# A change to a kernel

A Trainium2 kernel in Tile for eight cores. Each change is traced through the code before it is run; then its result is given, and at the end why.

## The inputs

From the reference program:

~~~python
kernel_name = 'mk_seq_postln_d1_jaxref_r8_9f6494'
_drawn_inputs = setup_float32
def setup_float32(seed: int=0):
    np.random.seed(seed)
    _w = jnp.asarray
    def _L0_attn_setup():
        import jax, jax.numpy as jnp
        import numpy as np
        import math
        DIM = 128
        NUM_HEADS = 16
        HEAD_DIM = DIM // NUM_HEADS
        BATCH = 4
        SEQ = 512
        def _feature_map(x, R):
            x = x / math.sqrt(HEAD_DIM)
            proj = jnp.einsum('bhnd,dm->bhnm', x, R)
            sq_norm = jnp.sum(x * x, axis=-1, keepdims=True)
            return jnp.exp(proj - 0.5 * sq_norm)
        key = jax.random.key(0)
        ks = jax.random.split(key, 10)
        s = 1.0 / math.sqrt(DIM)
        return {'x': jax.random.normal(ks[0], (BATCH, SEQ, DIM), dtype=jnp.float32), 'Wq': jax.random.normal(ks[1], (DIM, DIM), dtype=jnp.float32) * s, 'bq': jax.random.normal(ks[2], (DIM,), dtype=jnp.float32) * 0.01, 'Wk': jax.random.normal(ks[3], (DIM, DIM), dtype=jnp.float32) * s, 'bk': jax.random.normal(ks[4], (DIM,), dtype=jnp.float32) * 0.01, 'Wv': jax.random.normal(ks[5], (DIM, DIM), dtype=jnp.float32) * s, 'bv': jax.random.normal(ks[6], (DIM,), dtype=jnp.float32) * 0.01, 'Wo': jax.random.normal(ks[7], (DIM, DIM), dtype=jnp.float32) * s, 'bo': jax.random.normal(ks[8], (DIM,), dtype=jnp.float32) * 0.01, 'R': jax.random.normal(ks[9], (HEAD_DIM, HEAD_DIM), dtype=jnp.float32) * 0.4}
    _L0_attn_in = _L0_attn_setup()
    def _L0_ffn_setup():
        import jax, jax.numpy as jnp
        import numpy as np
        E, H, I, K = (8, 128, 256, 2)
        B, S = (4, 256)
        key = jax.random.key(0)
        k1, k2, k3, k4 = jax.random.split(key, 4)
        x = jax.random.normal(k1, (B, S, H), dtype=jnp.float32)
        router_w = jax.random.uniform(k2, (E, H), dtype=jnp.float32, minval=-1.0, maxval=1.0) / np.sqrt(H).astype(np.float32)
        w13 = jax.random.normal(k3, (E, H, 2 * I), dtype=jnp.float32) * 0.02
        w2 = jax.random.normal(k4, (E, I, H), dtype=jnp.float32) * 0.02
        return {'x': x, 'router_w': router_w, 'w13': w13, 'w2': w2}
    _L0_ffn_in = _L0_ffn_setup()
    _d = {'L0_attn_x': _L0_attn_in['x'], 'L0_attn_Wq': _L0_attn_in['Wq'], 'L0_attn_bq': _L0_attn_in['bq'], 'L0_attn_Wk': _L0_attn_in['Wk'], 'L0_attn_bk': _L0_attn_in['bk'], 'L0_attn_Wv': _L0_attn_in['Wv'], 'L0_attn_bv': _L0_attn_in['bv'], 'L0_attn_Wo': _L0_attn_in['Wo'], 'L0_attn_bo': _L0_attn_in['bo'], 'L0_attn_R': _L0_attn_in['R'], 'L0_ffn_router_w': _L0_ffn_in['router_w'], 'L0_ffn_w13': _L0_ffn_in['w13'], 'L0_ffn_w2': _L0_ffn_in['w2']}
    _x0 = _d['L0_attn_x']
    _d['L0_attn_x'] = jax.random.normal(jax.random.fold_in(jax.random.key(0), 1), (32, 256, 128), dtype=_x0.dtype)
    del _x0
    return _d
def setup_float32(seed=0):
    import zlib
    import numpy as np
    out = dict(_drawn_inputs(seed))
    spreads = {}
    factors = {'L0_attn_bq': 8.0,
     'L0_attn_bk': 8.0,
     'L0_attn_bo': 8.0,
     'L0_ffn_router_w': 8.0,
     'L0_ffn_w13': 8.0,
     'L0_ffn_w2': 8.0}
    for name, (base, spread) in spreads.items():
        noise = np.random.default_rng([zlib.crc32(name.encode()), seed]).standard_normal(out[name].shape)
        drawn = base * np.exp(spread * noise) if base else spread * noise
        out[name] = jnp.asarray(drawn.astype(out[name].dtype))
    for name, factor in factors.items():
        out[name] = (out[name] * factor).astype(out[name].dtype)
    return out
def setup_inputs():
    return {k: jnp.asarray(v).astype(jnp.bfloat16) for k, v in setup_float32(0).items()}
~~~

## The kernel

This version passes the check below.

~~~python
import concourse.bass as bass
from concourse import mybir
from concourse.libnrt import (
    PhysicalAddress,
    get_dma_mask_from_physical,
    logical_to_physical_core_id,
)
F32 = mybir.dt.float32
BF16 = mybir.dt.bfloat16
F16 = mybir.dt.float16
ACT = mybir.ActivationFunctionType
ALU = mybir.AluOpType
AX = mybir.AxisListType
P = 128
NCORES = 8
E = 8
NB = 4
BT = 256
def input_shard_spec():
    return {"L0_attn_x": (("core_a", "core_b", "hbm"), None, None)}
def kernel(tc, ins, outs):
    nc = tc.nc
    groups = [list(range(NCORES))]
    with (
        tc.sbuf_pool(name="const", bufs=1) as const,
        tc.sbuf_pool(name="work", bufs=2) as work,
        tc.sbuf_pool(name="moe", bufs=4) as moe,
        tc.tile_pool(name="dram", bufs=NB, space=bass.MemoryType.DRAM) as dram,
        tc.psum_pool(name="ps", bufs=6) as psum,
        tc.psum_pool(name="psy", bufs=2) as psumy,
    ):
        gath = const.tile([P, NCORES, 8, P], BF16, name="gath")
        with tc.collective(replica_groups=groups, shared_outs=[gath[:]], sems=NB) as cc:
            body(tc, nc, ins, outs[0], const, work, moe, dram, psum, psumy, gath, cc)
def body(tc, nc, ins, out, const, work, moe, dram, psum, psumy, gath, cc):
    x = ins["L0_attn_x"]
    ob = const.tile([P, 8, P], BF16, name="ob")
    ones = const.tile([P, P], BF16, name="ones")
    nc.gpsimd.memset(ones[:], 1.0)
    ident = const.tile([P, P], BF16, name="ident")
    nc.gpsimd.affine_select(
        out=ident[:], in_=ones[:], pattern=[[-1, P]], base=0, channel_multiplier=1,
        compare_op=ALU.is_equal, fill=0.0,
    )
    mask = const.tile([P, 16, 8], F16, name="mask")
    nc.gpsimd.affine_select(
        out=mask[:], in_=ones[:].rearrange("p (a b) -> p a b", b=8), pattern=[[-8, 16], [0, 8]],
        base=0, channel_multiplier=1, compare_op=ALU.is_ge, fill=0.0,
    )
    nc.gpsimd.affine_select(
        out=mask[:], in_=mask[:], pattern=[[8, 16], [0, 8]],
        base=7, channel_multiplier=-1, compare_op=ALU.is_ge, fill=0.0,
    )
    mhalf = const.tile([P, 4], F32, name="mhalf")
    nc.gpsimd.memset(mhalf[:], -0.5)
    xt = const.tile([P, NB, 2, P], BF16, name="xt")
    wraw = const.tile([P, 4, P], BF16, name="wraw")
    rsb = const.tile([P, 8], BF16, name="rsb")
    bqk = const.tile([P, 2], BF16, name="bqk")
    brow = const.tile([1, 2, 2, P], BF16, name="brow")
    rwraw = const.tile([E, P], BF16, name="rwraw")
    w13 = const.tile([P, E, 512], BF16, name="w13")
    w2 = const.tile([P, E, 2, P], BF16, name="w2")
    nc.sync.dma_start(out=xt[:, 0], in_=x[0].rearrange("(p j) d -> p j d", j=2))
    for i, k in enumerate(["Wq", "Wk", "Wv", "Wo"]):
        nc.scalar.dma_start(out=wraw[:, i, :], in_=ins["L0_attn_" + k][:, :])
    nc.sync.dma_start(out=rsb[:], in_=ins["L0_attn_R"][:, :].partition_broadcast(16))
    nc.sync.dma_start(out=bqk[:, 0:1], in_=ins["L0_attn_bq"][:].unsqueeze(1))
    nc.sync.dma_start(out=bqk[:, 1:2], in_=ins["L0_attn_bk"][:].unsqueeze(1))
    nc.sync.dma_start(out=xt[:, 1:4], in_=x[1:4].rearrange("b (p j) d -> p b j d", j=2))
    for i, k in enumerate(["bv", "bo"]):
        nc.scalar.dma_start(
            out=brow[0:1, i], in_=ins["L0_attn_" + k][:].partition_broadcast(2).unsqueeze(0)
        )
    nc.scalar.dma_start(out=rwraw[:], in_=ins["L0_ffn_router_w"][:, :])
    for e in range(0, E, 2):
        nc.sync.dma_start(
            out=w13[:, e : e + 2], in_=ins["L0_ffn_w13"][e : e + 2].rearrange("e h i -> h e i")
        )
    for e in range(0, E, 4):
        nc.sync.dma_start(
            out=w2[:, e : e + 4],
            in_=ins["L0_ffn_w2"][e : e + 4].rearrange("e (b p) h -> p e b h", p=P),
        )
    id16 = const.tile([P, P], F16, name="id16")
    nc.vector.tensor_copy(id16[:], ident[:])
    ob16 = const.tile([P, 16], F16, name="ob16")
    nc.vector.tensor_copy(ob16[:].unsqueeze(2), mask[:, :, 0:1])
    negm = const.tile([P, P], F16, name="negm")
    nc.vector.tensor_scalar(
        out=negm[:].rearrange("p (a b) -> p a b", b=8), in0=mask[:], scalar1=-0.0625, scalar2=None, op0=ALU.mult
    )
    rblk = const.tile([P, P], F16, name="rblk")
    rs = const.tile([P, 8], F32, name="rs")
    nc.vector.tensor_scalar(
        out=rs[:], in0=rsb[:], scalar1=float(8.0 ** -0.5), scalar2=None, op0=ALU.mult
    )
    nc.vector.tensor_tensor(
        out=rblk[:].rearrange("p (a b) -> p a b", b=8), in0=mask[:],
        in1=rs[:].unsqueeze(1).to_broadcast([P, 16, 8]), op=ALU.mult,
    )
    wT = const.tile([P, 4, P], BF16, name="wT")
    rwT = const.tile([P, E], BF16, name="rwT")
    xT = const.tile([P, NB, 2, P], BF16, name="xT")
    qp = const.tile([P, NB, 2, P], BF16, name="qp")
    kvb = const.tile([P, NB, P], F16, name="kvb")
    x1T = const.tile([P, NB, 2, P], F16, name="x1T")
    wbc = const.tile([P, NB, E, BT], F16, name="wbc")
    st = {}
    def mm(o, l, r, start, stop):
        nc.tensor.matmul(o, lhsT=l, rhs=r, start=start, stop=stop, skip_group_check=True)
    def flat(ap):
        return ap.rearrange("p t n -> p (t n)")
    def s_xT(b):
        ps = psum.tile([P, 2, P], BF16, name="ps_x", tag="mm")
        for t in range(2):
            nc.tensor.transpose(ps[:, t, :], xt[:, b, t, :], ident[:])
        nc.vector.tensor_copy(xT[:, b], ps[:])
        if b == 0:
            ps = psum.tile([P, 4, P], BF16, name="ps_w", tag="mm")
            for i in range(4):
                nc.tensor.transpose(ps[:, i, :], wraw[:, i, :], ident[:])
            nc.vector.tensor_copy(wT[:], ps[:])
    def s_qk(b):
        hat = work.tile([P, 2, BT], F16, name="hat")
        sq = work.tile([P, 2, BT], F16, name="sq")
        ps = psum.tile([P, 2, BT], F32, name="ps_q", tag="mm")
        for i in range(2):
            mm(ps[:, i], wT[:, i, :], flat(xT[:, b]), True, True)
        for i in range(2):
            nc.scalar.activation(out=hat[:, i], in_=ps[:, i], func=ACT.Identity, bias=bqk[:, i : i + 1])
        nc.vector.tensor_tensor(out=sq[:], in0=hat[:], in1=hat[:], op=ALU.mult)
        pv = psum.tile([P, 2, P], F32, name="ps_v", tag="mm")
        mm(flat(pv[:]), ones[0:1, :], flat(brow[0:1, 0]), True, False)
        for t in range(2):
            mm(pv[:, t], xT[:, b, t], wT[:, 2, :], False, t == 1)
        v = work.tile([P, 2, P], F16, name="v")
        nc.scalar.activation(out=v[:], in_=pv[:], func=ACT.Copy)
        st[b] = dict(hat=hat, sq=sq, v=v)
    def s_exp(b):
        hat, sq = st[b]["hat"], st[b]["sq"]
        ps = psum.tile([P, 2, P], F32, name="ps_k", tag="mm")
        for t in range(2):
            mm(ps[:, t], hat[:, 1, t * P : (t + 1) * P], rblk[:], t == 0, False)
            mm(ps[:, t], sq[:, 1, t * P : (t + 1) * P], negm[:], False, t == 1)
        kp = work.tile([P, 2, P], F16, name="kp")
        nc.scalar.activation(out=kp[:], in_=ps[:], func=ACT.Exp)
        ps = psum.tile([P, BT], F32, name="ps_a", tag="mm")
        mm(ps[:], rblk[:], hat[:, 0], True, False)
        mm(ps[:], negm[:], sq[:, 0], False, True)
        nc.scalar.activation(out=flat(qp[:, b]), in_=ps[:], func=ACT.Exp)
        st[b]["kp"] = kp
    def s_kv(b):
        pk = psum.tile([P, P], F32, name="ps_kv", tag="mm")
        for t in range(2):
            mm(pk[:], st[b]["kp"][:, t], st[b]["v"][:, t], t == 0, t == 1)
        pz = psum.tile([P, 2, 16], F32, name="ps_s", tag="mm")
        for t in range(2):
            mm(pz[:, t], qp[:, b, t], ob16[:], t == 0, t == 1)
        nc.vector.tensor_tensor(
            out=kvb[:, b], in0=pk[:], in1=mask[:].rearrange("p a b -> p (a b)"), op=ALU.mult
        )
        z = work.tile([P, 32], F32, name="z")
        nc.vector.tensor_scalar(out=z[:], in0=flat(pz[:]), scalar1=1e-8, scalar2=None, op0=ALU.add)
        nc.vector.reciprocal(z[:], z[:])
        st[b]["z"] = z
    def s_o(b):
        po = psum.tile([P, 2, P], F32, name="ps_o", tag="mm")
        for t in range(2):
            mm(po[:, t], qp[:, b, t], kvb[:, b], t == 0, t == 1)
        on = work.tile([P, 2, P], F16, name="on")
        nc.vector.tensor_tensor(
            out=on[:].rearrange("p t (h d) -> p (t h) d", d=8),
            in0=po[:].rearrange("p t (h d) -> p (t h) d", d=8),
            in1=st[b]["z"][:].unsqueeze(2).to_broadcast([P, 32, 8]),
            op=ALU.mult,
        )
        ps = psum.tile([P, 2, P], F16, name="ps_ot", tag="mm")
        for t in range(2):
            nc.tensor.transpose(ps[:, t], on[:, t], id16[:])
        onT = work.tile([P, 2, P], F16, name="onT")
        nc.scalar.activation(out=onT[:], in_=ps[:], func=ACT.Copy)
        st[b]["onT"] = onT
    def stats(ps):
        sta = work.tile([P, 2, 6], F32, name="sta")
        mv = work.tile([P, 2, 2], F32, name="mv")
        for t in range(2):
            nc.vector.bn_stats(sta[:, t], ps[:, t])
        for t in range(2):
            nc.vector.bn_aggr(mv[:, t], sta[:, t])
        ve = work.tile([P, 2], F32, name="ve")
        nc.gpsimd.tensor_scalar(
            out=ve[:].unsqueeze(2), in0=mv[:, :, 1:2], scalar1=1e-5, scalar2=None, op0=ALU.add
        )
        rstd = work.tile([P, 2], F32, name="rstd")
        nc.gpsimd.tensor_tensor(out=rstd[:], in0=ve[:], in1=mhalf[:, 0:2], op=ALU.pow)
        return mv, rstd
    def s_ln1(b):
        pr = psum.tile([P, 2, P], F32, name="ps_r", tag="mm")
        mm(flat(pr[:]), ones[0:1, :], flat(brow[0:1, 1]), True, False)
        for t in range(2):
            mm(pr[:, t], xT[:, b, t], ident[:], False, False)
        for t in range(2):
            mm(pr[:, t], st[b]["onT"][:, t], wT[:, 3, :], False, t == 1)
        x1 = work.tile([P, 2, P], F16, name="x1")
        mv, rstd = stats(pr)
        for t in range(2):
            nc.vector.tensor_scalar(
                out=x1[:, t], in0=pr[:, t], scalar1=mv[:, t, 0:1], scalar2=rstd[:, t : t + 1],
                op0=ALU.subtract, op1=ALU.mult,
            )
        ps = psum.tile([P, 2, P], F16, name="ps_xt", tag="mm")
        for t in range(2):
            nc.tensor.transpose(ps[:, t], x1[:, t], id16[:])
        nc.vector.tensor_copy(x1T[:, b], ps[:])
    def s_route(b):
        if b == 0:
            ps = psum.tile([P, E], BF16, name="ps_rw", tag="mm")
            nc.tensor.transpose(ps[:], rwraw[:], ident[0:E, 0:E])
            nc.vector.tensor_copy(rwT[:], ps[:])
        pl = psum.tile([P, 2, E], F32, name="ps_l", tag="mm")
        for t in range(2):
            mm(pl[:, t], x1T[:, b, t], rwT[:], t == 0, t == 1)
        lg = work.tile([P, 2, E], F32, name="lg")
        nc.vector.tensor_copy(lg[:], pl[:])
        m8 = work.tile([P, 2, 8], F32, name="m8")
        for t in range(2):
            nc.vector.max(m8[:, t], lg[:, t])
        sh = work.tile([P, 2, E], F32, name="sh")
        nc.vector.tensor_tensor(
            out=sh[:], in0=lg[:], in1=m8[:, :, 0:1].to_broadcast([P, 2, E]), op=ALU.subtract
        )
        th = work.tile([P, 2, E], F32, name="th")
        nc.scalar.activation(out=th[:], in_=sh[:], func=ACT.Tanh, scale=0.5)
        den = work.tile([P, 2, E], F32, name="den")
        nc.vector.tensor_scalar(
            out=den[:], in0=th[:], scalar1=-1.0, scalar2=1.0, op0=ALU.mult, op1=ALU.add
        )
        nc.vector.reciprocal(den[:], den[:])
        pe = work.tile([P, 2, E], F32, name="pe")
        nc.vector.scalar_tensor_tensor(
            out=pe[:], in0=th[:], scalar=1.0, in1=den[:], op0=ALU.add, op1=ALU.mult
        )
        pm = work.tile([P, 2, E], F32, name="pm")
        ws = work.tile([P, 2], F32, name="ws")
        zs = work.tile([P, 2], F32, name="zs")
        for t in range(2):
            nc.vector.scalar_tensor_tensor(
                out=pm[:, t], in0=lg[:, t], scalar=m8[:, t, 1:2], in1=pe[:, t],
                op0=ALU.is_ge, op1=ALU.mult, accum_out=ws[:, t : t + 1],
            )
        nc.vector.tensor_reduce(out=zs[:], in_=pe[:], op=ALU.add, axis=AX.X)
        nc.vector.scalar_tensor_tensor(
            out=ws[:], in0=zs[:], scalar=1e-6, in1=ws[:], op0=ALU.mult, op1=ALU.add
        )
        nc.vector.reciprocal(ws[:], ws[:])
        gate = work.tile([P, 2, E], F16, name="gate")
        nc.vector.tensor_tensor(
            out=gate[:], in0=pm[:], in1=ws[:].unsqueeze(2).to_broadcast([P, 2, E]), op=ALU.mult
        )
        st[b]["gate"] = gate
        if b == 0:
            return
        pg = psum.tile([E, 2, P], F16, name="ps_g", tag="mm")
        for t in range(2):
            nc.tensor.transpose(pg[:, t], gate[:, t], id16[:])
        gT = work.tile([E, BT], F16, name="gT")
        nc.scalar.activation(out=gT[:], in_=flat(pg[:]), func=ACT.Copy)
        gd = dram.tile([E, BT], F16, name="gd")
        nc.sync.dma_start(out=gd[:], in_=gT[:])
        nc.sync.dma_start(out=wbc[:, b], in_=gd[:].partition_broadcast(P))
    def m_gate(b, e):
        if e == 0:
            st[b]["py"] = psumy.tile([P, 2, P], F32, name="py")
            st[b]["sil"] = {}
            st[b]["xg"] = {}
        s = moe.tile([P, 2, BT], BF16, name="sil", bufs=10)
        ps = psum.tile([P, 2, BT], F32, name="ps_gate", tag="mm")
        for k in range(2):
            mm(ps[:, k], w13[:, e, k * P : (k + 1) * P], flat(x1T[:, b]), True, True)
        nc.scalar.activation(out=s[:], in_=ps[:], func=ACT.Silu)
        st[b]["sil"][e] = s
    def m_xg(b, e):
        xg = moe.tile([P, 2, BT], F16, name="xg")
        if b == 0:
            ps = psum.tile([P, 2, 2, P], F32, name="ps_wb", tag="mm")
            for k in range(2):
                for t in range(2):
                    mm(ps[:, k, t], st[b]["gate"][:, t, e + k : e + k + 1].to_broadcast([P, P]), id16[:], k + t == 0, k + t == 2)
            src = ps[:].rearrange("p k t n -> p k (t n)")
        else:
            src = wbc[:, b, e : e + 2]
        nc.vector.tensor_tensor(
            out=xg[:], in0=src, in1=flat(x1T[:, b]).unsqueeze(1).to_broadcast([P, 2, BT]), op=ALU.mult
        )
        st[b]["xg"][e] = xg[:, 0]
        st[b]["xg"][e + 1] = xg[:, 1]
    def m_up(b, e):
        py = st[b]["py"]
        if e % 2 == 0:
            m_xg(b, e)
        if e == 0:
            for t in range(2):
                mm(py[:, t], x1T[:, b, t], id16[:], t == 0, False)
        h = moe.tile([P, 2, BT], BF16, name="h")
        ps = psum.tile([P, 2, BT], F32, name="ps_up", tag="mm")
        for k in range(2):
            mm(ps[:, k], w13[:, e, 256 + k * P : 256 + (k + 1) * P], st[b]["xg"][e], True, True)
        nc.vector.tensor_tensor(out=h[:], in0=ps[:], in1=st[b]["sil"][e][:], op=ALU.mult)
        st[b]["h%d" % e] = h
    def m_down(b, e):
        py, h = st[b]["py"], st[b]["h%d" % e]
        for k in range(2):
            for t in range(2):
                mm(py[:, t], h[:, k, t * P : (t + 1) * P], w2[:, e, k], False, e == E - 1 and k == 1 and t == 1)
    def m_out(b):
        py = st[b]["py"]
        mv, rstd = stats(py)
        nb = work.tile([P, 2], F32, name="nb")
        nc.vector.scalar_tensor_tensor(
            out=nb[:], in0=mv[:, :, 0], scalar=-1.0, in1=rstd[:], op0=ALU.mult, op1=ALU.mult
        )
        for t in range(2):
            nc.scalar.activation(
                out=ob[:, 2 * b + t], in_=py[:, t], func=ACT.Identity,
                bias=nb[:, t : t + 1], scale=rstd[:, t : t + 1],
            )
        for arm in tc.SwitchCoreId([mybir.EngineType.Pool, mybir.EngineType.SP]):
            rank = arm.logical % NCORES
            base = arm.logical - rank
            phys = [
                logical_to_physical_core_id(base + r, arm.node_id_4, trn_type="TRN2")
                for r in range(NCORES)
            ]
            masks = [get_dma_mask_from_physical(phys[r], phys[0]) for r in range(1, NCORES)]
            if rank == 0:
                cc.wait_entry_barrier(synchronizes=[gath[:]])
                nc.sync.dma_start(
                    out=out[b].rearrange("(p j) d -> p j d", j=2), in_=ob[:, 2 * b : 2 * b + 2]
                )
                cc.wait_inc(cc.sems[b], sum(bin(m).count("1") for m in masks), acquire=[gath[:]])
                nc.sync.dma_start(
                    out=out[b + 4 :: 4].rearrange("r (p j) d -> p r (j d)", j=2),
                    in_=gath[:, 1:, 2 * b : 2 * b + 2].rearrange("p r j d -> p r (j d)"),
                )
            else:
                pa = PhysicalAddress.from_phys(phys[0], node_id=arm.node_id_4)
                cc.remote_dma(
                    gath[:, rank, 2 * b : 2 * b + 2],
                    ob[:, 2 * b : 2 * b + 2],
                    remote_sem=cc.sems[b],
                    pid=pa.pnc,
                    routing_id=pa.rid,
                    dma_engine_mask=masks[rank - 1],
                )
    stages = [s_xT, s_qk, s_exp, s_kv, s_o, s_ln1, s_route]
    NS = len(stages)
    glag, dlag = 4, 2
    def moe_step(b, e):
        if e < E:
            m_gate(b, e)
        if 0 <= e - glag < E:
            m_up(b, e - glag)
        if 0 <= e - glag - dlag < E:
            m_down(b, e - glag - dlag)
        if e - glag - dlag == E - 1:
            m_out(b)
    for k in range(NS + E * NB + glag + dlag + 1):
        for b in range(NB):
            s = k - 2 * b
            if 0 <= s < NS:
                stages[s](b)
        for b in range(NB):
            s = k - NS - E * b
            if 0 <= s < E + glag + dlag:
                moe_step(b, s)
~~~

## The check

Each version is built for the chip and then run in the instruction-level simulator with its race detector on. The run must end, and the outputs must be finite and agree with the reference within bounds. A version can fail by a data race, a semaphore race, a deadlock, NaN or inf, wrong values, a read of memory that it has not written, or a refusal by the build. The simulator fills memory that was never written with NaN and refuses most reads of bytes that still belong to an earlier tile. Tile gives a tile its slot at its first write; tiles of one tag take their slots in the order in which the code first writes them, while other ready work may be reordered; a deadlock over slots is found when the kernel is built.

## Change 1, to the kernel above

~~~diff
--- before.py
+++ after.py
@@ -16,6 +16,8 @@
 E = 8
 NB = 4
 BT = 256
+NH = 2
+HT = 512
 def input_shard_spec():
     return {"L0_attn_x": (("core_a", "core_b", "hbm"), None, None)}
 def kernel(tc, ins, outs):
@@ -35,6 +37,38 @@
 def body(tc, nc, ins, out, const, work, moe, dram, psum, psumy, gath, cc):
     x = ins["L0_attn_x"]
     ob = const.tile([P, 8, P], BF16, name="ob")
+    xt = const.tile([P, NB, 2, P], BF16, name="xt")
+    wraw = const.tile([P, 4, P], BF16, name="wraw")
+    rsb = const.tile([P, 8], BF16, name="rsb")
+    bqk = const.tile([P, 2], BF16, name="bqk")
+    brow = const.tile([1, 2, 4, P], BF16, name="brow")
+    rwraw = const.tile([E, P], BF16, name="rwraw")
+    w13 = const.tile([P, E, 512], BF16, name="w13")
+    w2 = const.tile([P, E, 2, P], BF16, name="w2")
+    def load_x(h):
+        nc.sync.dma_start(
+            out=xt[:, 2 * h : 2 * h + 2], in_=x[2 * h : 2 * h + 2].rearrange("b (p j) d -> p b j d", j=2)
+        )
+    WI = {"Wk": 0, "Wq": 1, "Wv": 2, "Wo": 3}
+    def load_w(k):
+        nc.sync.dma_start(out=wraw[:, WI[k], :], in_=ins["L0_attn_" + k][:, :])
+    load_x(0)
+    load_w("Wk")
+    load_w("Wq")
+    nc.sync.dma_start(out=bqk[:, 0:1], in_=ins["L0_attn_bk"][:].unsqueeze(1))
+    nc.sync.dma_start(out=bqk[:, 1:2], in_=ins["L0_attn_bq"][:].unsqueeze(1))
+    load_w("Wv")
+    load_x(1)
+    load_w("Wo")
+    for e in range(0, E, 2):
+        nc.sync.dma_start(
+            out=w13[:, e : e + 2], in_=ins["L0_ffn_w13"][e : e + 2].rearrange("e h i -> h e i")
+        )
+    for e in range(0, E, 4):
+        nc.sync.dma_start(
+            out=w2[:, e : e + 4],
+            in_=ins["L0_ffn_w2"][e : e + 4].rearrange("e (b p) h -> p e b h", p=P),
+        )
     ones = const.tile([P, P], BF16, name="ones")
     nc.gpsimd.memset(ones[:], 1.0)
     ident = const.tile([P, P], BF16, name="ident")
@@ -42,6 +76,12 @@
         out=ident[:], in_=ones[:], pattern=[[-1, P]], base=0, channel_multiplier=1,
         compare_op=ALU.is_equal, fill=0.0,
     )
+    nc.gpsimd.dma_start(out=rsb[:], in_=ins["L0_attn_R"][:, :].partition_broadcast(16))
+    for i, k in enumerate(["bv", "bo"]):
+        nc.gpsimd.dma_start(
+            out=brow[0:1, i], in_=ins["L0_attn_" + k][:].partition_broadcast(4).unsqueeze(0)
+        )
+    nc.gpsimd.dma_start(out=rwraw[:], in_=ins["L0_ffn_router_w"][:, :])
     mask = const.tile([P, 16, 8], F16, name="mask")
     nc.gpsimd.affine_select(
         out=mask[:], in_=ones[:].rearrange("p (a b) -> p a b", b=8), pattern=[[-8, 16], [0, 8]],
@@ -53,37 +93,12 @@
     )
     mhalf = const.tile([P, 4], F32, name="mhalf")
     nc.gpsimd.memset(mhalf[:], -0.5)
-    xt = const.tile([P, NB, 2, P], BF16, name="xt")
-    wraw = const.tile([P, 4, P], BF16, name="wraw")
-    rsb = const.tile([P, 8], BF16, name="rsb")
-    bqk = const.tile([P, 2], BF16, name="bqk")
-    brow = const.tile([1, 2, 2, P], BF16, name="brow")
-    rwraw = const.tile([E, P], BF16, name="rwraw")
-    w13 = const.tile([P, E, 512], BF16, name="w13")
-    w2 = const.tile([P, E, 2, P], BF16, name="w2")
-    nc.sync.dma_start(out=xt[:, 0], in_=x[0].rearrange("(p j) d -> p j d", j=2))
-    for i, k in enumerate(["Wq", "Wk", "Wv", "Wo"]):
-        nc.scalar.dma_start(out=wraw[:, i, :], in_=ins["L0_attn_" + k][:, :])
-    nc.sync.dma_start(out=rsb[:], in_=ins["L0_attn_R"][:, :].partition_broadcast(16))
-    nc.sync.dma_start(out=bqk[:, 0:1], in_=ins["L0_attn_bq"][:].unsqueeze(1))
-    nc.sync.dma_start(out=bqk[:, 1:2], in_=ins["L0_attn_bk"][:].unsqueeze(1))
-    nc.sync.dma_start(out=xt[:, 1:4], in_=x[1:4].rearrange("b (p j) d -> p b j d", j=2))
-    for i, k in enumerate(["bv", "bo"]):
-        nc.scalar.dma_start(
-            out=brow[0:1, i], in_=ins["L0_attn_" + k][:].partition_broadcast(2).unsqueeze(0)
-        )
-    nc.scalar.dma_start(out=rwraw[:], in_=ins["L0_ffn_router_w"][:, :])
-    for e in range(0, E, 2):
-        nc.sync.dma_start(
-            out=w13[:, e : e + 2], in_=ins["L0_ffn_w13"][e : e + 2].rearrange("e h i -> h e i")
-        )
-    for e in range(0, E, 4):
-        nc.sync.dma_start(
-            out=w2[:, e : e + 4],
-            in_=ins["L0_ffn_w2"][e : e + 4].rearrange("e (b p) h -> p e b h", p=P),
-        )
+    warm = const.tile([P, 1], F32, name="warm")
+    nc.scalar.activation(out=warm[:], in_=ones[:, 0:1], func=ACT.Exp)
     id16 = const.tile([P, P], F16, name="id16")
     nc.vector.tensor_copy(id16[:], ident[:])
+    idc = const.tile([P, P], BF16, name="idc")
+    nc.vector.tensor_scalar(out=idc[:], in0=ident[:], scalar1=-1.0 / P, scalar2=None, op0=ALU.add)
     ob16 = const.tile([P, 16], F16, name="ob16")
     nc.vector.tensor_copy(ob16[:].unsqueeze(2), mask[:, :, 0:1])
     negm = const.tile([P, P], F16, name="negm")
@@ -99,223 +114,247 @@
         out=rblk[:].rearrange("p (a b) -> p a b", b=8), in0=mask[:],
         in1=rs[:].unsqueeze(1).to_broadcast([P, 16, 8]), op=ALU.mult,
     )
-    wT = const.tile([P, 4, P], BF16, name="wT")
+    wT = const.tile([P, 3, P], BF16, name="wT")
+    woc = const.tile([P, P], F16, name="woc")
+    boc = const.tile([1, 4, P], F16, name="boc")
     rwT = const.tile([P, E], BF16, name="rwT")
-    xT = const.tile([P, NB, 2, P], BF16, name="xT")
-    qp = const.tile([P, NB, 2, P], BF16, name="qp")
+    xT = const.tile([P, NH, 4, P], BF16, name="xT")
+    qp = const.tile([P, NH, 4, P], BF16, name="qp")
     kvb = const.tile([P, NB, P], F16, name="kvb")
-    x1T = const.tile([P, NB, 2, P], F16, name="x1T")
-    wbc = const.tile([P, NB, E, BT], F16, name="wbc")
+    x1T = const.tile([P, NH, 4, P], F16, name="x1T")
+    wbc = const.tile([P, NH, E, HT], F16, name="wbc")
     st = {}
     def mm(o, l, r, start, stop):
         nc.tensor.matmul(o, lhsT=l, rhs=r, start=start, stop=stop, skip_group_check=True)
     def flat(ap):
         return ap.rearrange("p t n -> p (t n)")
-    def s_xT(b):
-        ps = psum.tile([P, 2, P], BF16, name="ps_x", tag="mm")
-        for t in range(2):
-            nc.tensor.transpose(ps[:, t, :], xt[:, b, t, :], ident[:])
-        nc.vector.tensor_copy(xT[:, b], ps[:])
-        if b == 0:
-            ps = psum.tile([P, 4, P], BF16, name="ps_w", tag="mm")
-            for i in range(4):
-                nc.tensor.transpose(ps[:, i, :], wraw[:, i, :], ident[:])
-            nc.vector.tensor_copy(wT[:], ps[:])
-    def s_qk(b):
-        hat = work.tile([P, 2, BT], F16, name="hat")
-        sq = work.tile([P, 2, BT], F16, name="sq")
-        ps = psum.tile([P, 2, BT], F32, name="ps_q", tag="mm")
-        for i in range(2):
-            mm(ps[:, i], wT[:, i, :], flat(xT[:, b]), True, True)
-        for i in range(2):
-            nc.scalar.activation(out=hat[:, i], in_=ps[:, i], func=ACT.Identity, bias=bqk[:, i : i + 1])
-        nc.vector.tensor_tensor(out=sq[:], in0=hat[:], in1=hat[:], op=ALU.mult)
-        pv = psum.tile([P, 2, P], F32, name="ps_v", tag="mm")
+    def s_xT(h):
+        ps = psum.tile([P, 4, P], BF16, name="ps_x", tag="mm")
+        for t in range(4):
+            nc.tensor.transpose(ps[:, t, :], xt[:, 2 * h + t // 2, t % 2, :], ident[:])
+        nc.vector.tensor_copy(xT[:, h], ps[:])
+        if h == 0:
+            for i in range(2):
+                ps = psum.tile([P, P], BF16, name="ps_w", tag="mm")
+                nc.tensor.transpose(ps[:], wraw[:, i, :], ident[:])
+                nc.scalar.activation(out=wT[:, i, :], in_=ps[:], func=ACT.Copy)
+    def s_qk(h):
+        hat = work.tile([P, 2, HT], F16, name="hat")
+        sq = work.tile([P, 2, HT], F16, name="sq")
+        st[h] = dict(hat=hat, sq=sq)
+        pk = psum.tile([P, HT], F32, name="ps_k", tag="mm")
+        mm(pk[:], wT[:, 0, :], flat(xT[:, h]), True, True)
+        nc.scalar.activation(out=hat[:, 0], in_=pk[:], func=ACT.Identity, bias=bqk[:, 0:1])
+        nc.vector.tensor_tensor(out=sq[:, 0], in0=hat[:, 0], in1=hat[:, 0], op=ALU.mult)
+        pq = psum.tile([P, HT], F32, name="ps_q", tag="mm")
+        mm(pq[:], wT[:, 1, :], flat(xT[:, h]), True, True)
+        nc.vector.tensor_scalar(
+            out=hat[:, 1], in0=pq[:], scalar1=bq32[:, 0:1], scalar2=None, op0=ALU.add
+        )
+        nc.vector.tensor_tensor(out=sq[:, 1], in0=hat[:, 1], in1=hat[:, 1], op=ALU.mult)
+        if h == 0:
+            ps = psum.tile([P, P], BF16, name="ps_w", tag="mm")
+            nc.tensor.transpose(ps[:], wraw[:, 2, :], ident[:])
+            nc.scalar.activation(out=wT[:, 2, :], in_=ps[:], func=ACT.Copy)
+        pv = psum.tile([P, 4, P], F32, name="ps_v", tag="mm")
         mm(flat(pv[:]), ones[0:1, :], flat(brow[0:1, 0]), True, False)
-        for t in range(2):
-            mm(pv[:, t], xT[:, b, t], wT[:, 2, :], False, t == 1)
-        v = work.tile([P, 2, P], F16, name="v")
+        for t in range(4):
+            mm(pv[:, t], xT[:, h, t], wT[:, 2, :], False, t == 3)
+        v = work.tile([P, 4, P], F16, name="v")
         nc.scalar.activation(out=v[:], in_=pv[:], func=ACT.Copy)
-        st[b] = dict(hat=hat, sq=sq, v=v)
-    def s_exp(b):
-        hat, sq = st[b]["hat"], st[b]["sq"]
-        ps = psum.tile([P, 2, P], F32, name="ps_k", tag="mm")
-        for t in range(2):
-            mm(ps[:, t], hat[:, 1, t * P : (t + 1) * P], rblk[:], t == 0, False)
-            mm(ps[:, t], sq[:, 1, t * P : (t + 1) * P], negm[:], False, t == 1)
-        kp = work.tile([P, 2, P], F16, name="kp")
+        st[h]["v"] = v
+    def s_exp(h):
+        hat, sq = st[h]["hat"], st[h]["sq"]
+        ps = psum.tile([P, 4, P], F32, name="ps_ka", tag="mm")
+        for t in range(4):
+            mm(ps[:, t], hat[:, 0, t * P : (t + 1) * P], rblk[:], t == 0, False)
+        for t in range(4):
+            mm(ps[:, t], sq[:, 0, t * P : (t + 1) * P], negm[:], False, t == 3)
+        kp = work.tile([P, 4, P], F16, name="kp")
         nc.scalar.activation(out=kp[:], in_=ps[:], func=ACT.Exp)
-        ps = psum.tile([P, BT], F32, name="ps_a", tag="mm")
-        mm(ps[:], rblk[:], hat[:, 0], True, False)
-        mm(ps[:], negm[:], sq[:, 0], False, True)
-        nc.scalar.activation(out=flat(qp[:, b]), in_=ps[:], func=ACT.Exp)
-        st[b]["kp"] = kp
-    def s_kv(b):
-        pk = psum.tile([P, P], F32, name="ps_kv", tag="mm")
-        for t in range(2):
-            mm(pk[:], st[b]["kp"][:, t], st[b]["v"][:, t], t == 0, t == 1)
-        pz = psum.tile([P, 2, 16], F32, name="ps_s", tag="mm")
-        for t in range(2):
-            mm(pz[:, t], qp[:, b, t], ob16[:], t == 0, t == 1)
+        ps = psum.tile([P, HT], F32, name="ps_qa", tag="mm")
+        mm(ps[:], rblk[:], hat[:, 1], True, False)
+        mm(ps[:], negm[:], sq[:, 1], False, True)
+        nc.scalar.activation(out=flat(qp[:, h]), in_=ps[:], func=ACT.Exp)
+        st[h]["kp"] = kp
+    def s_kv(h):
+        pk = psum.tile([P, 2, P], F32, name="ps_kv", tag="mm")
+        for t in range(4):
+            mm(pk[:, t // 2], st[h]["kp"][:, t], st[h]["v"][:, t], t == 0, t == 3)
+        pz = psum.tile([P, 4, 16], F32, name="ps_s", tag="mm")
+        for t in range(4):
+            mm(pz[:, t], qp[:, h, t], ob16[:], t == 0, t == 3)
         nc.vector.tensor_tensor(
-            out=kvb[:, b], in0=pk[:], in1=mask[:].rearrange("p a b -> p (a b)"), op=ALU.mult
-        )
-        z = work.tile([P, 32], F32, name="z")
+            out=kvb[:, 2 * h : 2 * h + 2], in0=pk[:],
+            in1=mask[:].rearrange("p a b -> p (a b)").unsqueeze(1).to_broadcast([P, 2, P]), op=ALU.mult,
+        )
+        z = work.tile([P, 64], F32, name="z")
         nc.vector.tensor_scalar(out=z[:], in0=flat(pz[:]), scalar1=1e-8, scalar2=None, op0=ALU.add)
         nc.vector.reciprocal(z[:], z[:])
-        st[b]["z"] = z
-    def s_o(b):
-        po = psum.tile([P, 2, P], F32, name="ps_o", tag="mm")
-        for t in range(2):
-            mm(po[:, t], qp[:, b, t], kvb[:, b], t == 0, t == 1)
-        on = work.tile([P, 2, P], F16, name="on")
+        st[h]["z"] = z
+    def s_o(h):
+        po = psum.tile([P, 4, P], F32, name="ps_o", tag="mm")
+        for t in range(4):
+            mm(po[:, t], qp[:, h, t], kvb[:, 2 * h + t // 2], t == 0, t == 3)
+        on = work.tile([P, 4, P], F16, name="on")
         nc.vector.tensor_tensor(
             out=on[:].rearrange("p t (h d) -> p (t h) d", d=8),
             in0=po[:].rearrange("p t (h d) -> p (t h) d", d=8),
-            in1=st[b]["z"][:].unsqueeze(2).to_broadcast([P, 32, 8]),
+            in1=st[h]["z"][:].unsqueeze(2).to_broadcast([P, 64, 8]),
             op=ALU.mult,
         )
-        ps = psum.tile([P, 2, P], F16, name="ps_ot", tag="mm")
-        for t in range(2):
+        ps = psum.tile([P, 4, P], F16, name="ps_ot", tag="mm")
+        for t in range(4):
             nc.tensor.transpose(ps[:, t], on[:, t], id16[:])
-        onT = work.tile([P, 2, P], F16, name="onT")
+        onT = work.tile([P, 4, P], F16, name="onT")
         nc.scalar.activation(out=onT[:], in_=ps[:], func=ACT.Copy)
-        st[b]["onT"] = onT
-    def stats(ps):
+        st[h]["onT"] = onT
+    def s_wo(h):
+        if h:
+            return
+        ps = psum.tile([P, P], BF16, name="ps_w", tag="mm")
+        nc.tensor.transpose(ps[:], wraw[:, 3, :], ident[:])
+        nmean = work.tile([P, 2], F32, name="nmean")
+        nc.vector.tensor_reduce(out=nmean[:, 0:1], in_=ps[:], op=ALU.add, axis=AX.X)
+        nc.vector.tensor_scalar(out=nmean[:, 0:1], in0=nmean[:, 0:1], scalar1=-1.0 / P, scalar2=None, op0=ALU.mult)
+        nc.vector.tensor_scalar(out=woc[:], in0=ps[:], scalar1=nmean[:, 0:1], scalar2=None, op0=ALU.add)
+        nc.vector.tensor_reduce(out=nmean[0:1, 1:2], in_=brow[0:1, 1, 0], op=ALU.add, axis=AX.X)
+        nc.vector.tensor_scalar(
+            out=nmean[0:1, 1:2], in0=nmean[0:1, 1:2], scalar1=-1.0 / P, scalar2=None, op0=ALU.mult
+        )
+        nc.vector.tensor_scalar(
+            out=flat(boc[:]), in0=flat(brow[0:1, 1]), scalar1=nmean[0:1, 1:2], scalar2=None, op0=ALU.add
+        )
+        ps = psum.tile([P, E], BF16, name="ps_rw", tag="mm")
+        nc.tensor.transpose(ps[:], rwraw[:], ident[0:E, 0:E])
+        nc.vector.tensor_copy(rwT[:], ps[:])
+    def s_ln1(h):
+        pr = psum.tile([P, 4, P], F32, name="ps_r", tag="mm")
+        mm(flat(pr[:]), ones[0:1, :], flat(boc[:]), True, False)
+        for t in range(4):
+            mm(pr[:, t], xT[:, h, t], idc[:], False, False)
+        for t in range(4):
+            mm(pr[:, t], st[h]["onT"][:, t], woc[:], False, t == 3)
+        r16 = work.tile([P, 4, P], F16, name="r16")
+        ssq = work.tile([P, 4], F32, name="ssq")
+        junk = work.tile([P, P], BF16, name="junk")
+        for t in range(4):
+            nc.scalar.activation(
+                out=junk[:], in_=pr[:, t], func=ACT.Square, scale=float(P ** -0.5), accum_out=ssq[:, t : t + 1]
+            )
+        nc.vector.tensor_copy(r16[:], pr[:])
+        rstd = work.tile([P, 4], F32, name="rstd4")
+        nc.gpsimd.tensor_scalar(
+            out=rstd[:], in0=ssq[:], scalar1=1e-5, scalar2=-0.5, op0=ALU.add, op1=ALU.pow
+        )
+        dg = work.tile([P, 4, P], F16, name="dg")
+        ps = psum.tile([P, 4, P], F32, name="ps_xt", tag="mm")
+        for t in range(4):
+            nc.vector.tensor_scalar(
+                out=dg[:, t], in0=id16[:], scalar1=rstd[:, t : t + 1], scalar2=None, op0=ALU.mult
+            )
+        for t in range(4):
+            mm(ps[:, t], r16[:, t], dg[:, t], t == 0, t == 3)
+        nc.scalar.activation(out=x1T[:, h], in_=ps[:], func=ACT.Copy)
+    def s_route(h):
+        pl = psum.tile([P, 4, E], F32, name="ps_l", tag="mm")
+        for t in range(4):
+            mm(pl[:, t], x1T[:, h, t], rwT[:], t == 0, t == 3)
+        lg = work.tile([P, 4, E], F32, name="lg")
+        nc.vector.tensor_copy(lg[:], pl[:])
+        m8 = work.tile([P, 4, 8], F32, name="m8")
+        for t in range(4):
+            nc.vector.max(m8[:, t], lg[:, t])
+        sh = work.tile([P, 4, E], F32, name="sh")
+        nc.vector.tensor_tensor(
+            out=sh[:], in0=lg[:], in1=m8[:, :, 0:1].to_broadcast([P, 4, E]), op=ALU.subtract
+        )
+        th = work.tile([P, 4, E], F32, name="th")
+        nc.scalar.activation(out=th[:], in_=sh[:], func=ACT.Tanh, scale=0.5)
+        sel = work.tile([P, 4, E], F32, name="sel")
+        nc.vector.tensor_tensor(
+            out=sel[:], in0=lg[:], in1=m8[:, :, 1:2].to_broadcast([P, 4, E]), op=ALU.is_ge
+        )
+        den = work.tile([P, 4, E], F32, name="den")
+        nc.vector.tensor_scalar(
+            out=den[:], in0=th[:], scalar1=-1.0, scalar2=1.0, op0=ALU.mult, op1=ALU.add
+        )
+        nc.vector.reciprocal(den[:], den[:])
+        pe = work.tile([P, 4, E], F32, name="pe")
+        nc.vector.scalar_tensor_tensor(
+            out=pe[:], in0=th[:], scalar=1.0, in1=den[:], op0=ALU.add, op1=ALU.mult
+        )
+        pm = work.tile([P, 4, E], F32, name="pm")
+        nc.vector.tensor_tensor(out=pm[:], in0=pe[:], in1=sel[:], op=ALU.mult)
+        ws = work.tile([P, 4], F32, name="ws")
+        zs = work.tile([P, 4], F32, name="zs")
+        nc.vector.tensor_reduce(out=zs[:], in_=pe[:], op=ALU.add, axis=AX.X)
+        nc.vector.tensor_reduce(out=ws[:], in_=pm[:], op=ALU.add, axis=AX.X)
+        nc.vector.scalar_tensor_tensor(
+            out=ws[:], in0=zs[:], scalar=1e-6, in1=ws[:], op0=ALU.mult, op1=ALU.add
+        )
+        nc.vector.reciprocal(ws[:], ws[:])
+        gate = work.tile([P, 4, E], F16, name="gate")
+        nc.vector.tensor_tensor(
+            out=gate[:], in0=pm[:], in1=ws[:].unsqueeze(2).to_broadcast([P, 4, E]), op=ALU.mult
+        )
+        st[h]["gate"] = gate
+        pg = psum.tile([E, 4, P], F16, name="ps_g", tag="mm")
+        for t in range(4):
+            nc.tensor.transpose(pg[:, t], gate[:, t], id16[:])
+        gT = work.tile([E, HT], F16, name="gT")
+        nc.scalar.activation(out=gT[:], in_=flat(pg[:]), func=ACT.Copy)
+        gd = dram.tile([E, HT], F16, name="gd")
+        nc.sync.dma_start(out=gd[:], in_=gT[:])
+        lo = LOCAL if h == 0 else 0
+        nc.sync.dma_start(out=wbc[:, h, lo:], in_=gd[lo:].partition_broadcast(P))
+    LOCAL = 3
+    def m_gate(h, e):
+        s = moe.tile([P, 2, HT], BF16, name="sil", bufs=8)
+        for k in range(2):
+            ps = psum.tile([P, HT], F32, name="ps_gate", tag="mm")
+            mm(ps[:], w13[:, e, k * P : (k + 1) * P], flat(x1T[:, h]), True, True)
+            nc.scalar.activation(out=s[:, k], in_=ps[:], func=ACT.Silu)
+        st[h]["sil%d" % e] = s
+    def m_xg(h, e):
+        xg = moe.tile([P, HT], F16, name="xg")
+        if h == 0 and e < LOCAL:
+            ps = psum.tile([P, 4, P], F32, name="ps_wb", tag="mm")
+            for t in range(4):
+                mm(ps[:, t], st[h]["gate"][:, t, e : e + 1].to_broadcast([P, P]), id16[:], t == 0, t == 3)
+            nc.vector.tensor_tensor(out=xg[:], in0=flat(ps[:]), in1=flat(x1T[:, h]), op=ALU.mult)
+        else:
+            nc.gpsimd.tensor_tensor(out=xg[:], in0=wbc[:, h, e], in1=flat(x1T[:, h]), op=ALU.mult)
+        st[h]["xg%d" % e] = xg
+    def m_up(h, e):
+        hh = moe.tile([P, 2, HT], BF16, name="h")
+        for k in range(2):
+            ps = psum.tile([P, HT], F32, name="ps_up", tag="mm")
+            mm(ps[:], w13[:, e, 256 + k * P : 256 + (k + 1) * P], st[h]["xg%d" % e][:], True, True)
+            nc.vector.tensor_tensor(out=hh[:, k], in0=ps[:], in1=st[h]["sil%d" % e][:, k], op=ALU.mult)
+        st[h]["h%d" % e] = hh
+    def m_down(h, e):
+        if e == 0:
+            py = psumy.tile([P, 4, P], F32, name="py")
+            st[h]["py"] = py
+            for t in range(4):
+                mm(py[:, t], x1T[:, h, t], id16[:], t == 0, False)
+        py, hh = st[h]["py"], st[h]["h%d" % e]
+        for t in range(4):
+            for k in range(2):
+                mm(py[:, t], hh[:, k, t * P : (t + 1) * P], w2[:, e, k], False, e == E - 1 and k == 1 and t == 3)
+    def m_out(b):
+        py = st[b // 2]["py"][:, 2 * (b % 2) : 2 * (b % 2) + 2]
         sta = work.tile([P, 2, 6], F32, name="sta")
         mv = work.tile([P, 2, 2], F32, name="mv")
         for t in range(2):
-            nc.vector.bn_stats(sta[:, t], ps[:, t])
+            nc.vector.bn_stats(sta[:, t], py[:, t])
         for t in range(2):
             nc.vector.bn_aggr(mv[:, t], sta[:, t])
-        ve = work.tile([P, 2], F32, name="ve")
+        rstd = work.tile([P, 2], F32, name="rstd")
         nc.gpsimd.tensor_scalar(
-            out=ve[:].unsqueeze(2), in0=mv[:, :, 1:2], scalar1=1e-5, scalar2=None, op0=ALU.add
-        )
-        rstd = work.tile([P, 2], F32, name="rstd")
-        nc.gpsimd.tensor_tensor(out=rstd[:], in0=ve[:], in1=mhalf[:, 0:2], op=ALU.pow)
-        return mv, rstd
-    def s_ln1(b):
-        pr = psum.tile([P, 2, P], F32, name="ps_r", tag="mm")
-        mm(flat(pr[:]), ones[0:1, :], flat(brow[0:1, 1]), True, False)
-        for t in range(2):
-            mm(pr[:, t], xT[:, b, t], ident[:], False, False)
-        for t in range(2):
-            mm(pr[:, t], st[b]["onT"][:, t], wT[:, 3, :], False, t == 1)
-        x1 = work.tile([P, 2, P], F16, name="x1")
-        mv, rstd = stats(pr)
-        for t in range(2):
-            nc.vector.tensor_scalar(
-                out=x1[:, t], in0=pr[:, t], scalar1=mv[:, t, 0:1], scalar2=rstd[:, t : t + 1],
-                op0=ALU.subtract, op1=ALU.mult,
-            )
-        ps = psum.tile([P, 2, P], F16, name="ps_xt", tag="mm")
-        for t in range(2):
-            nc.tensor.transpose(ps[:, t], x1[:, t], id16[:])
-        nc.vector.tensor_copy(x1T[:, b], ps[:])
-    def s_route(b):
-        if b == 0:
-            ps = psum.tile([P, E], BF16, name="ps_rw", tag="mm")
-            nc.tensor.transpose(ps[:], rwraw[:], ident[0:E, 0:E])
-            nc.vector.tensor_copy(rwT[:], ps[:])
-        pl = psum.tile([P, 2, E], F32, name="ps_l", tag="mm")
-        for t in range(2):
-            mm(pl[:, t], x1T[:, b, t], rwT[:], t == 0, t == 1)
-        lg = work.tile([P, 2, E], F32, name="lg")
-        nc.vector.tensor_copy(lg[:], pl[:])
-        m8 = work.tile([P, 2, 8], F32, name="m8")
-        for t in range(2):
-            nc.vector.max(m8[:, t], lg[:, t])
-        sh = work.tile([P, 2, E], F32, name="sh")
-        nc.vector.tensor_tensor(
-            out=sh[:], in0=lg[:], in1=m8[:, :, 0:1].to_broadcast([P, 2, E]), op=ALU.subtract
-        )
-        th = work.tile([P, 2, E], F32, name="th")
-        nc.scalar.activation(out=th[:], in_=sh[:], func=ACT.Tanh, scale=0.5)
-        den = work.tile([P, 2, E], F32, name="den")
-        nc.vector.tensor_scalar(
-            out=den[:], in0=th[:], scalar1=-1.0, scalar2=1.0, op0=ALU.mult, op1=ALU.add
-        )
-        nc.vector.reciprocal(den[:], den[:])
-        pe = work.tile([P, 2, E], F32, name="pe")
-        nc.vector.scalar_tensor_tensor(
-            out=pe[:], in0=th[:], scalar=1.0, in1=den[:], op0=ALU.add, op1=ALU.mult
-        )
-        pm = work.tile([P, 2, E], F32, name="pm")
-        ws = work.tile([P, 2], F32, name="ws")
-        zs = work.tile([P, 2], F32, name="zs")
-        for t in range(2):
-            nc.vector.scalar_tensor_tensor(
-                out=pm[:, t], in0=lg[:, t], scalar=m8[:, t, 1:2], in1=pe[:, t],
-                op0=ALU.is_ge, op1=ALU.mult, accum_out=ws[:, t : t + 1],
-            )
-        nc.vector.tensor_reduce(out=zs[:], in_=pe[:], op=ALU.add, axis=AX.X)
-        nc.vector.scalar_tensor_tensor(
-            out=ws[:], in0=zs[:], scalar=1e-6, in1=ws[:], op0=ALU.mult, op1=ALU.add
-        )
-        nc.vector.reciprocal(ws[:], ws[:])
-        gate = work.tile([P, 2, E], F16, name="gate")
-        nc.vector.tensor_tensor(
-            out=gate[:], in0=pm[:], in1=ws[:].unsqueeze(2).to_broadcast([P, 2, E]), op=ALU.mult
-        )
-        st[b]["gate"] = gate
-        if b == 0:
-            return
-        pg = psum.tile([E, 2, P], F16, name="ps_g", tag="mm")
-        for t in range(2):
-            nc.tensor.transpose(pg[:, t], gate[:, t], id16[:])
-        gT = work.tile([E, BT], F16, name="gT")
-        nc.scalar.activation(out=gT[:], in_=flat(pg[:]), func=ACT.Copy)
-        gd = dram.tile([E, BT], F16, name="gd")
-        nc.sync.dma_start(out=gd[:], in_=gT[:])
-        nc.sync.dma_start(out=wbc[:, b], in_=gd[:].partition_broadcast(P))
-    def m_gate(b, e):
-        if e == 0:
-            st[b]["py"] = psumy.tile([P, 2, P], F32, name="py")
-            st[b]["sil"] = {}
-            st[b]["xg"] = {}
-        s = moe.tile([P, 2, BT], BF16, name="sil", bufs=10)
-        ps = psum.tile([P, 2, BT], F32, name="ps_gate", tag="mm")
-        for k in range(2):
-            mm(ps[:, k], w13[:, e, k * P : (k + 1) * P], flat(x1T[:, b]), True, True)
-        nc.scalar.activation(out=s[:], in_=ps[:], func=ACT.Silu)
-        st[b]["sil"][e] = s
-    def m_xg(b, e):
-        xg = moe.tile([P, 2, BT], F16, name="xg")
-        if b == 0:
-            ps = psum.tile([P, 2, 2, P], F32, name="ps_wb", tag="mm")
-            for k in range(2):
-                for t in range(2):
-                    mm(ps[:, k, t], st[b]["gate"][:, t, e + k : e + k + 1].to_broadcast([P, P]), id16[:], k + t == 0, k + t == 2)
-            src = ps[:].rearrange("p k t n -> p k (t n)")
-        else:
-            src = wbc[:, b, e : e + 2]
-        nc.vector.tensor_tensor(
-            out=xg[:], in0=src, in1=flat(x1T[:, b]).unsqueeze(1).to_broadcast([P, 2, BT]), op=ALU.mult
-        )
-        st[b]["xg"][e] = xg[:, 0]
-        st[b]["xg"][e + 1] = xg[:, 1]
-    def m_up(b, e):
-        py = st[b]["py"]
-        if e % 2 == 0:
-            m_xg(b, e)
-        if e == 0:
-            for t in range(2):
-                mm(py[:, t], x1T[:, b, t], id16[:], t == 0, False)
-        h = moe.tile([P, 2, BT], BF16, name="h")
-        ps = psum.tile([P, 2, BT], F32, name="ps_up", tag="mm")
-        for k in range(2):
-            mm(ps[:, k], w13[:, e, 256 + k * P : 256 + (k + 1) * P], st[b]["xg"][e], True, True)
-        nc.vector.tensor_tensor(out=h[:], in0=ps[:], in1=st[b]["sil"][e][:], op=ALU.mult)
-        st[b]["h%d" % e] = h
-    def m_down(b, e):
-        py, h = st[b]["py"], st[b]["h%d" % e]
-        for k in range(2):
-            for t in range(2):
-                mm(py[:, t], h[:, k, t * P : (t + 1) * P], w2[:, e, k], False, e == E - 1 and k == 1 and t == 1)
-    def m_out(b):
-        py = st[b]["py"]
-        mv, rstd = stats(py)
+            out=rstd[:].unsqueeze(2), in0=mv[:, :, 1:2], scalar1=1e-5, scalar2=-0.5, op0=ALU.add, op1=ALU.pow
+        )
         nb = work.tile([P, 2], F32, name="nb")
         nc.vector.scalar_tensor_tensor(
             out=nb[:], in0=mv[:, :, 0], scalar=-1.0, in1=rstd[:], op0=ALU.mult, op1=ALU.mult
@@ -325,6 +364,8 @@
                 out=ob[:, 2 * b + t], in_=py[:, t], func=ACT.Identity,
                 bias=nb[:, t : t + 1], scale=rstd[:, t : t + 1],
             )
+        m_send(b)
+    def m_send(b):
         for arm in tc.SwitchCoreId([mybir.EngineType.Pool, mybir.EngineType.SP]):
             rank = arm.logical % NCORES
             base = arm.logical - rank
@@ -353,24 +394,24 @@
                     routing_id=pa.rid,
                     dma_engine_mask=masks[rank - 1],
                 )
-    stages = [s_xT, s_qk, s_exp, s_kv, s_o, s_ln1, s_route]
-    NS = len(stages)
-    glag, dlag = 4, 2
-    def moe_step(b, e):
-        if e < E:
-            m_gate(b, e)
-        if 0 <= e - glag < E:
-            m_up(b, e - glag)
-        if 0 <= e - glag - dlag < E:
-            m_down(b, e - glag - dlag)
-        if e - glag - dlag == E - 1:
-            m_out(b)
-    for k in range(NS + E * NB + glag + dlag + 1):
-        for b in range(NB):
-            s = k - 2 * b
-            if 0 <= s < NS:
-                stages[s](b)
-        for b in range(NB):
-            s = k - NS - E * b
-            if 0 <= s < E + glag + dlag:
-                moe_step(b, s)
+    bq32 = const.tile([P, 1], F32, name="bq32")
+    nc.vector.tensor_copy(bq32[:], bqk[:, 1:2])
+    stages = [s_xT, s_qk, s_exp, s_wo, s_kv, s_o, s_ln1, s_route]
+    for k in range(len(stages) + 1):
+        for h in range(NH):
+            if 0 <= k - h < len(stages):
+                stages[k - h](h)
+    glag, dlag = 4, 1
+    N = NH * E
+    for i in range(N + glag + dlag):
+        if i < N:
+            m_gate(i // E, i % E)
+        if 0 <= i - glag < N:
+            m_xg((i - glag) // E, (i - glag) % E)
+            m_up((i - glag) // E, (i - glag) % E)
+        j = i - glag - dlag
+        if 0 <= j < N:
+            m_down(j // E, j % E)
+            if j % E == E - 1:
+                m_out(2 * (j // E))
+                m_out(2 * (j // E) + 1)
~~~

### Trace

1. Diff inventory.
- Constants: `NH = 2`, `HT = 512`. Batches are now handled in halves of two.
- Loads move ahead of the mask building. x, the weights, the q and k biases, w13 and w2 go on SP. R, bv, bo and the router go on Pool. `wraw` is reordered k, q, v, o, and `brow` becomes [1,2,4,P].
- New const tiles: `warm`, `idc`, `woc`, `boc`, `bq32`. `wT` shrinks to 3 matrices. `xT`, `qp`, `x1T`, `wbc` become per-half.
- Stages use [P,4,P] PSUM tiles under tag `mm` (6 slots). `s_wo` is new and `s_ln1` is rewritten.
- MoE: `sil` bufs 8, `xg` and `h` bufs 4, `py` [P,4,P] F32 with bufs 2. Part of xg is on Pool.
- `m_out` slices `py`; `m_send` holds the old remote block. The driver loops are new.

2. Names and load order. `bq32` and `LOCAL` are assigned below `s_qk` and `s_route`, which use them. Both are bound before `for k in range(len(stages) + 1)` calls any stage. `bqk[:, 1:2]` is loaded from `bq`, and `bq32` copies that column. `WI` puts Wk at 0 and Wq at 1; `s_qk` writes k to `hat[:, 0]` with `bqk[:, 0:1]` (bk) and q to `hat[:, 1]` with `bq32`. `s_exp` uses `hat[:, 0]` for kp and `hat[:, 1]` for qp. The swap is consistent.

3. Driver. With 8 stages and two halves, k runs 0..8. At k=0 s_xT(0) runs; at k=1 s_qk(0) and s_xT(1); at k=4 s_kv(0) and s_wo(1), which returns; at k=8 s_route(1). `woc`, `boc`, `rwT` are written at k=3 by s_wo(0), before s_ln1(0) at k=6. `wT[:, 0:2]` is written in s_xT(0), and `wT[:, 2]` in s_qk(0) just before its use. No read precedes its writer.

4. PSUM size and flags. [P,4,P] F32 is 4*128*4 = 2048 bytes, one bank, so 6 + 2 fill the eight banks. Does a single start per bank suffice for four regions? The Trainium skill's PSUM page says a first matmul clears the bits of the whole bank in the quadrants it writes, and a later one overwrites where the bit is clear. In `ps_ka`, t=0 starts, t=1..3 find clear bits and overwrite, then four `negm` matmuls add. In `ps_kv`, t=0 starts region 0, t=1 adds, t=2 overwrites region 1, t=3 adds. `py` starts at t=0 with the residual, then all 64 products add. In `pr` the bias matmul covers all 512 columns with start, and the rest add. Each group is sound because TensorE writes land in issue order.

5. Shapes by half. `xt[:, 2*h + t//2, t%2]` gives t=3 of half 1 as batch 3, j=1. `kvb[:, 2*h + t//2]` matches. `pz` is [P,4,16], flattened to 64, matching `z` and `(t h)` = 64. `m_out(b)` takes `py` columns 2*(b%2)..+2 of half b//2, and writes `ob[:, 2*b+t]` as before.

6. Is the centred layer norm the same function? The transposed Wo holds input features on partitions and outputs along the free axis, so subtracting each partition's free-axis mean centres the output. `idc` is I - 1/128: its entries -1/128 and 127/128 are exact in BF16, so x is centred exactly. `boc` centres the bias. Thus `pr` has zero mean, and Square with scale 128**-0.5 summed gives the variance. `(ssq + 1e-5)**-0.5` is then the right factor.

7. Then `mm(ps[:, t], r16[:, t], dg[:, t], ...)` gives out[d, n] = r16[n, d]*rstd[n], the transposed normalised value. Rounding: r16, dg and x1T are F16, each about 2^-11 or better. A rounding of rstd scales a whole token, so it leaves the routing order alone; the other roundings are comparable to the old F16 x1. `woc` in F16 rounds less than BF16 would. A rare near-tie in routing could flip, though the rounding is not much larger than before.

8. Operand legality. `ssq` and `mv` are SBUF, so Pool's `tensor_scalar` with add then pow touches no PSUM. Pow on Pool appeared before as a tensor_tensor; the immediate form is new and the Trainium skill does not say which forms take it. Its arithmetic on positive values is finite. The Pool xg multiply reads `wbc` and `x1T`, both SBUF F16. DVE operations each have at most one PSUM tensor; `woc` takes PSUM plus an SBUF scalar. The accumulator `ssq` and the reduce outputs are F32.

9. Gate broadcast. For h=0, `lo = 3`: `wbc[:, 0, 3:]` is [P,5,512] from `gd[3:]`. Experts 0..2 take the matmul branch under `e < LOCAL`. For h=1, lo=0 fills all eight. Is an unwritten `wbc[:, 0, 0:3]` read? Only the else branch reads `wbc`, so it is not.

10. Slots. Half tiles such as `hat`, `kp`, `gate` have exactly two instances on two slots. In `s_ln1`, `pr` and `ps_xt` hold two of six mm slots, and `pr` is freed by Square and copy without any later mm tile. In the MoE, iteration i writes sil i; sil i-8 was read by m_up at iteration i-4. `h` lives one iteration, and xg is consumed in its own iteration. mm tiles for gate, wb and up are each drained by ACT or DVE from operands produced earlier. `py` has two instances on two slots. `sta`, `mv`, `rstd`, `nb` have four on two slots, and each pair is consumed before the next b+2 needs it. No slot cycle appears.

11. Shared-bank readers. ACT Square and the DVE copy both read `pr`; m_out(1)'s bn_stats reads the bank ACT reads for b=0. Could they collide? These are accesses to one tile by two engines, and Tile serializes same-bank pairs within a tensor.

12. Remote path. `m_send(0)` and `m_send(1)` follow at j=7 (i=12), and 2 and 3 at j=15 (i=20). Four sems are each used once, with unchanged expected counts. Could SP on rank 0, waiting, starve a peer? Peers reach their send without data from rank 0's later work, and all SP loads and `wbc` broadcasts come earlier in the code. Pool xg for half 1 may be delayed on rank 0, but peers do not need it. How the entry barrier is signalled is not printed.

13. Space. `wbc` is 2*8*512*2 = 16384 bytes, the same as 4*8*256*2. sil is 8*2048 = 16 KiB, work tiles double to a few KiB each, and the total is far under the usable size.

14. Weighing. No certain fault was found. The riskiest new accesses are the skipped `wbc` rows, closed by `if h == 0 and e < LOCAL:`, and the mean-free norm, closed by `idc`, `woc` and `boc` all being centred. Residual risk is in the Pool pow form and in routing ties. The forecast is that it passes.

Verdict before the run: it passes the check (chance of passing: 86 in 100).

### Result

The version was refused by the build.

~~~text
AssertionError: tensor_scalar on nc.gpsimd: op0=add and op1=pow must each be one of bypass, add, subtract, mult, max, min, is_equal, is_gt, is_ge, is_le, is_lt, the Pool engine's TENSOR_SCALAR op set (neuron-cc: NCC_IXCG966 "Instruction engine check failed (Pool)"; a bit-vector op pair is a Vector-engine-only form there, NCC_IBIR766). not_equal and the bit-vector ops run on nc.vector.tensor_scalar; divide, pow, mod and abs_max on neither engine's tensor_scalar
~~~

## Trying a fix

The message refuses a `tensor_scalar` on `nc.gpsimd` whose `op0=add` is legal but whose `op1=pow` is outside the Pool set it lists. It adds that pow runs on neither engine's `tensor_scalar`, so moving the instruction to Vector would not help. The change brought the form in at two places: `s_ln1` computes `rstd` from `ssq` with `scalar2=-0.5, op1=ALU.pow`, and `m_out` does the same from `mv[:, :, 1:2]`. The driver reaches `s_ln1` first. The version before the change added 1e-5 with `tensor_scalar` and took the power with `tensor_tensor` against `mhalf`, a form that passed the check. A repair is needed at both places, and that split can supply it. `mhalf` is still written as [P, 4], which covers the four columns of `s_ln1` and the two of `m_out`.

~~~diff
--- before.py
+++ after.py
@@ -244,8 +244,10 @@
             )
         nc.vector.tensor_copy(r16[:], pr[:])
+        ve = work.tile([P, 4], F32, name="ve4")
+        nc.gpsimd.tensor_scalar(
+            out=ve[:], in0=ssq[:], scalar1=1e-5, scalar2=None, op0=ALU.add
+        )
         rstd = work.tile([P, 4], F32, name="rstd4")
-        nc.gpsimd.tensor_scalar(
-            out=rstd[:], in0=ssq[:], scalar1=1e-5, scalar2=-0.5, op0=ALU.add, op1=ALU.pow
-        )
+        nc.gpsimd.tensor_tensor(out=rstd[:], in0=ve[:], in1=mhalf[:], op=ALU.pow)
         dg = work.tile([P, 4, P], F16, name="dg")
         ps = psum.tile([P, 4, P], F32, name="ps_xt", tag="mm")
@@ -352,8 +354,10 @@
         for t in range(2):
             nc.vector.bn_aggr(mv[:, t], sta[:, t])
+        ve = work.tile([P, 2], F32, name="ve")
+        nc.gpsimd.tensor_scalar(
+            out=ve[:].unsqueeze(2), in0=mv[:, :, 1:2], scalar1=1e-5, scalar2=None, op0=ALU.add
+        )
         rstd = work.tile([P, 2], F32, name="rstd")
-        nc.gpsimd.tensor_scalar(
-            out=rstd[:].unsqueeze(2), in0=mv[:, :, 1:2], scalar1=1e-5, scalar2=-0.5, op0=ALU.add, op1=ALU.pow
-        )
+        nc.gpsimd.tensor_tensor(out=rstd[:], in0=ve[:], in1=mhalf[:, 0:2], op=ALU.pow)
         nb = work.tile([P, 2], F32, name="nb")
         nc.vector.scalar_tensor_tensor(
~~~

Both pow instructions return to the add and `tensor_tensor` pair that the passing kernel used, with all operands F32 in SBUF, so this refusal cannot recur. The new tiles `ve4` and `ve` take 16 and 8 bytes per partition before padding, two slots each, and every instance is read at once. The build stopped early, so a later refusal may be hidden, and the F16 rounding of the centred norm is untested against the bounds. Passing remains more likely. Chance of passing: 82 in 100.

The patched version passed the check.

The run confirms that both instructions pass the build in split form and that no second fault the check can find lay behind the refusal, and that the centred norm's rounding stays within its bounds; the patched version was not run on a chip. The patch cures the fault. It gives up only the fusion of add and pow, one more Pool instruction at each place. The two hunks were run together, so neither is proven alone.

## Why change 1 failed

An op is legal only for an instruction on an engine that takes it, and both ops of a fused pair have to be. For `tensor_scalar` on `nc.gpsimd` the op list comes from the message. Before the change the Pool `tensor_scalar` in `stats` carried only `op0=ALU.add`, and pow stood in a separate `tensor_tensor` whose second operand was `mhalf`. The change left `mhalf` written but unread.

On a chip. The build refuses this version, so no program exists and nothing reaches a chip.

The trace in hindsight. Step 8 reached the right lines and passed over them. It noted that pow had stood before as a `tensor_tensor` and that "the immediate form is new", then closed with "Its arithmetic on positive values is finite." Finite arithmetic says nothing about whether an engine accepts an op, so support for pow in `tensor_scalar` was assumed. Step 14 named the Pool pow form only as residual risk, beside routing ties, and the patched version passed with the rounding unchanged.

The printed code carried a hint, not a proof: the starting kernel kept a whole tile, `mhalf`, filled with -0.5 and read only in `stats`, as the second operand of pow, where an immediate would have been shorter. The op list itself appears only in the message.

Step 12 asks whether a waiting SP on rank 0 could starve a peer, without saying where the wait falls. By default `cc.wait_inc` only announces a count and holds no engine; what waits is rank 0's later read of `gath`, a DMA issued from SP. The step's conclusion stands.

To carry over. When a change writes a new `tensor_scalar`, for instance by fusing two instructions, check each of op0 and op1 against the op set of that instruction on that engine; pow accepted in Pool's `tensor_tensor` does not carry over to `tensor_scalar`.
